# A change to a kernel

A Trainium2 kernel in raw Bass. Each change is traced through the code before it is run; then its result is given, and at the end why.

## The inputs

From the reference program:

~~~python
kernel_name = 'mk_macaron_d1_jaxref_r8_c95df2'
_drawn_inputs = setup_inputs
def setup_inputs(seed: int=0):
    np.random.seed(seed)
    _w = jnp.asarray
    def _L0_attn_setup():
        import jax, jax.numpy as jnp
        import numpy as np
        D = 128
        H = 16
        HD = D // H
        EPS = 1e-06
        def _rmsnorm(x, w):
            xf = x.astype(jnp.float32)
            var = jnp.mean(xf * xf, axis=-1, keepdims=True)
            return (w * (xf * jax.lax.rsqrt(var + EPS))).astype(x.dtype)
        key = jax.random.key(seed)
        ks = jax.random.split(key, 10)
        B, N = (2, 256)
        s = 0.02
        return {'x': jax.random.normal(ks[0], (B, N, D), jnp.float32), 'Wq': jax.random.normal(ks[1], (D, D + H), jnp.float32) * s, 'bq': jnp.zeros((D + H,), jnp.float32), 'Wk': jax.random.normal(ks[2], (D, D), jnp.float32) * s, 'bk': jnp.zeros((D,), jnp.float32), 'Wv': jax.random.normal(ks[3], (D, D), jnp.float32) * s, 'bv': jnp.zeros((D,), jnp.float32), 'Wo': jax.random.normal(ks[4], (D, D), jnp.float32) * s, 'bo': jnp.zeros((D,), jnp.float32), 'qn_w': jnp.ones((HD,), jnp.float32), 'kn_w': jnp.ones((HD,), jnp.float32)}
    _L0_attn_in = _L0_attn_setup()
    def _L0_ffn_setup():
        import jax, jax.numpy as jnp
        import numpy as np
        N_EMBD = 128
        N_STATE = 512
        key = jax.random.key(seed)
        k_x, k_w1, k_b1, k_w2, k_b2 = jax.random.split(key, 5)
        x = jax.random.normal(k_x, (4, 256, N_EMBD), dtype=jnp.float32)
        w1 = jax.random.normal(k_w1, (N_EMBD, N_STATE), dtype=jnp.float32) * (1.0 / np.sqrt(N_EMBD))
        b1 = jax.random.normal(k_b1, (N_STATE,), dtype=jnp.float32) * 0.02
        w2 = jax.random.normal(k_w2, (N_STATE, N_EMBD), dtype=jnp.float32) * (1.0 / np.sqrt(N_STATE))
        b2 = jax.random.normal(k_b2, (N_EMBD,), dtype=jnp.float32) * 0.02
        return {'x': x, 'w1': w1, 'b1': b1, 'w2': w2, 'b2': b2}
    _L0_ffn_in = _L0_ffn_setup()
    _d = {'L0_attn_x': _L0_attn_in['x'], 'L0_attn_Wq': _L0_attn_in['Wq'], 'L0_attn_bq': _L0_attn_in['bq'], 'L0_attn_Wk': _L0_attn_in['Wk'], 'L0_attn_bk': _L0_attn_in['bk'], 'L0_attn_Wv': _L0_attn_in['Wv'], 'L0_attn_bv': _L0_attn_in['bv'], 'L0_attn_Wo': _L0_attn_in['Wo'], 'L0_attn_bo': _L0_attn_in['bo'], 'L0_attn_qn_w': _L0_attn_in['qn_w'], 'L0_attn_kn_w': _L0_attn_in['kn_w'], 'L0_ffn_w1': _L0_ffn_in['w1'], 'L0_ffn_b1': _L0_ffn_in['b1'], 'L0_ffn_w2': _L0_ffn_in['w2'], 'L0_ffn_b2': _L0_ffn_in['b2']}
    _x0 = _d['L0_attn_x']
    _d['L0_attn_x'] = jax.random.normal(jax.random.fold_in(jax.random.key(seed), 1), (2, 1024, 128), dtype=_x0.dtype)
    del _x0
    return _d
def setup_inputs(seed=0):
    import zlib
    import numpy as np
    out = dict(_drawn_inputs(seed))
    spreads = {'L0_attn_bq': (0.0, 0.8),
     'L0_attn_bk': (0.0, 0.8),
     'L0_attn_bv': (0.0, 0.8),
     'L0_attn_bo': (0.0, 0.1),
     'L0_attn_qn_w': (1.0, 0.6),
     'L0_attn_kn_w': (1.0, 0.6)}
    factors = {'L0_attn_Wq': 8.0,
     'L0_attn_Wk': 8.0,
     'L0_attn_Wv': 8.0,
     'L0_attn_Wo': 5.772,
     'L0_ffn_b1': 5.068,
     'L0_ffn_b2': 3.329}
    for name, (base, spread) in spreads.items():
        noise = np.random.default_rng([zlib.crc32(name.encode()), seed]).standard_normal(out[name].shape)
        drawn = base * np.exp(spread * noise) if base else spread * noise
        out[name] = jnp.asarray(drawn.astype(out[name].dtype))
    for name, factor in factors.items():
        out[name] = (out[name] * factor).astype(out[name].dtype)
    return out
~~~

## The kernel

This version passes the check below.

~~~python
from contextlib import ExitStack
import numpy as np
import concourse.bass as bass
from concourse import mybir
F32 = mybir.dt.float32
BF16 = mybir.dt.bfloat16
I32 = mybir.dt.int32
U32 = mybir.dt.uint32
ALU = mybir.AluOpType
ACT = mybir.ActivationFunctionType
AX_X = mybir.AxisListType.X
LN_EPS = 1e-5
RMS_EPS = 1e-6
SHIFT_SAFE = 30.0
def macaron_kernel(nc, x, Wq, bq, Wk, bk, Wv, bv, Wo, bo, qn_w, kn_w, w1, b1, w2, b2, out):
    P = 128
    B, N, D = x.shape
    H = Wq.shape[1] - D
    HD = D // H
    F = w1.shape[1]
    T = B * N // P
    C = B * N // 512
    TC = T // C
    M = F // P
    assert (P, D, HD, TC, T, M) == (128, 128, 8, 4, 16, 4)
    HG = 4
    G = B * H // HG
    GB = G // B
    KT = N // P
    VW = HD + 1
    PAIRS = G // 2
    PROD = 9 * HD
    SH = 96
    ROWS = SH + 6
    STEPS = 2 * KT
    TILES = 2 * STEPS
    BT = 2 * TILES
    SBUF_OF = [0, 1, 2] * ((BT - 4) // 3) + [0, 1, 0, 2]
    PREV = [max([m for m in range(-BT, n) if SBUF_OF[m % BT] == SBUF_OF[n]]) for n in range(BT)]
    FREE3 = 3
    FREE2 = 2
    PB = 8
    ACC = 6
    LOADS = 13
    with ExitStack() as ctx:
        def sb(name, shape, dt=F32):
            return ctx.enter_context(nc.sbuf_tensor(name, shape, dt))
        def sem(name):
            return ctx.enter_context(nc.semaphore(name))
        ps = ctx.enter_context(nc.psum_tensor("ps", [P, 8, 512], F32))
        w1_sb = sb("w1_sb", [P, F])
        w2_sb = sb("w2_sb", [P, M, D])
        wq_sb = sb("wq_sb", [P, D + H])
        wk_sb = sb("wk_sb", [P, D])
        wv_sb = sb("wv_sb", [P, D])
        wo_sb = sb("wo_sb", [P, D])
        vec_rows = sb("vec_rows", [M + 4, P])
        vec_cols = sb("vec_cols", [P, M + 4])
        b1_col = vec_cols[:, 0:M]
        bq_col, bk_col, qn_col, kn_col = (vec_cols[:, M + n:M + n + 1] for n in range(4))
        qs_col = sb("qs_col", [P, 1])
        b2_row = sb("b2_row", [P, D])
        b2h_row = sb("b2h_row", [P, D])
        bo_row = sb("bo_row", [P, D])
        bv_row = sb("bv_row", [P, D])
        bg_row = sb("bg_row", [P, H])
        qn_row = sb("qn_row", [P, HD])
        kn_row = sb("kn_row", [P, HD])
        ident = sb("ident", [P, P])
        head_mean = sb("head_mean", [P, P])
        eps = sb("eps", [P, 1])
        x_in = sb("x_in", [P, T, D])
        x_b = sb("x_b", [P, T, D])
        x_1 = sb("x_1", [P, T, D])
        x_2 = sb("x_2", [P, T, D])
        y_out = x_in
        x_n = sb("x_n", [P, T, D])
        stats = sb("stats", [P, T, 6])
        mean_var = sb("mean_var", [P, T, 2])
        var_eps = sb("var_eps", [P, T])
        minus_half = sb("minus_half", [P, T])
        rstd = sb("rstd", [P, T])
        x_nT = sb("x_nT", [P, T * P])
        oT = x_nT
        qk = sb("qk", [P, C, 2, 512])
        qk_sq = sb("qk_sq", [P, 2, 512])
        qk_ms = sb("qk_ms", [P, C, 2, 512])
        parts = sb("parts", [P, 2, 3, N], BF16)
        v_aug = sb("v_aug", [P, G, KT, HG * VW])
        gate = sb("gate", [P, T, H])
        sig = sb("sig", [P, G, KT, HG])
        r_w = sb("r_w", [P, 4, HD])
        r_col = sb("r_col", [P, 8])
        r_bf = sb("r_bf", [P, 2], BF16)
        r_rows = sb("r_rows", [P, 3, N], BF16)
        flag = sb("flag", [P, 1], I32)
        q_st = [sb(f"q_st{p}", [P, HG, N], BF16) for p in range(2)]
        k_st = [sb(f"k_st{p}", [P, HG, N], BF16) for p in range(2)]
        v_st = [sb(f"v_st{p}", [P, KT, HG * VW]) for p in range(2)]
        probs = sb("probs", [P, PB, 1024])
        hT = probs[:, 0:4, :].rearrange("p (c m) (h n) -> p c (m h) n", c=2, h=2)
        acc_sb = sb("acc_sb", [P, 2, 512])
        r_den = sb("r_den", [P, 4, HG])
        fac = sb("fac", [P, 4, HG])
        o_nat = sb("o_nat", [P, T, D])
        mx = sb("mx", [P, HG * KT])
        mx_n = sb("mx_n", [HG * KT, P])
        mx_r = sb("mx_r", [HG * KT, P])
        mx_parts = sb("mx_parts", [HG * KT, 3, P], BF16)
        m_zero = sb("m_zero", [P, N], BF16)
        part_dram = [nc.dram_tensor(f"part_dram{s}", [B, H, 3, HD, N], BF16, kind="Internal").ap() for s in range(2)]
        m_dram = nc.dram_tensor("m_dram", [G, 3, HG * N], BF16, kind="Internal").ap()
        x_loaded = [sem(f"x_loaded{c}") for c in range(C)]
        w1_loaded = sem("w1_loaded")
        w2_loaded = sem("w2_loaded")
        vec_loaded = sem("vec_loaded")
        vec_psum = sem("vec_psum")
        vec_ready = sem("vec_ready")
        attn_w_loaded = sem("attn_w_loaded")
        rows_loaded = sem("rows_loaded")
        r_w_loaded = sem("r_w_loaded")
        wo_loaded = sem("wo_loaded")
        const_step = sem("const_step")
        consts_ready = sem("consts_ready")
        xb_ready = sem("xb_ready")
        xb2_ready = sem("xb2_ready")
        xb3_ready = sem("xb3_ready")
        stats_ready = [sem(f"stats_ready{k}") for k in range(3)]
        var_ready = sem("var_ready")
        rstd_ready = [sem(f"rstd_ready{k}") for k in range(3)]
        xn_ready = [sem(f"xn_ready{k}") for k in range(3)]
        turned = sem("turned")
        turned_copied = sem("turned_copied")
        h_psum = [sem(f"h_psum{k}") for k in range(2)]
        h_ready = [sem(f"h_ready{k}") for k in range(2)]
        y_psum = [sem(f"y_psum{k}") for k in range(2)]
        y_used = [sem(f"y_used{k}") for k in range(2)]
        dve_step = sem("dve_step")
        qk_psum = sem("qk_psum")
        v_psum = sem("v_psum")
        v_used = sem("v_used")
        gate_psum = sem("gate_psum")
        gate_sum = sem("gate_sum")
        gate_exp = sem("gate_exp")
        sig_ready = sem("sig_ready")
        sq_ready = sem("sq_ready")
        sum_ready = sem("sum_ready")
        ms_psum = sem("ms_psum")
        ms_ready = sem("ms_ready")
        ln_ready = sem("ln_ready")
        r_ready = sem("r_ready")
        parts_ready = sem("parts_ready")
        ones_ready = sem("ones_ready")
        r_known = sem("r_known")
        r_rows_ready = sem("r_rows_ready")
        stacks_clear = sem("stacks_clear")
        parts_stored = sem("parts_stored")
        m_stored = sem("m_stored")
        shift_rows_loaded = sem("shift_rows_loaded")
        ex_loaded = sem("ex_loaded")
        ex_scores = sem("ex_scores")
        ex_max = sem("ex_max")
        ex_mT = sem("ex_mT")
        ex_step = sem("ex_step")
        ex_parts = sem("ex_parts")
        ex_stored = sem("ex_stored")
        stack_loaded = [sem(f"stack_loaded{p}") for p in range(2)]
        stack_used = [sem(f"stack_used{p}") for p in range(2)]
        v_staged = [sem(f"v_staged{p}") for p in range(2)]
        v_st_used = [sem(f"v_st_used{p}") for p in range(2)]
        scores_ready = sem("scores_ready")
        probs_ready = sem("probs_ready")
        pv_done = sem("pv_done")
        acc_copied = sem("acc_copied")
        accT_psum = sem("accT_psum")
        norm_step = sem("norm_step")
        o_ready = sem("o_ready")
        o_psum = sem("o_psum")
        o_used = sem("o_used")
        out_ready = sem("out_ready")
        out_stored = sem("out_stored")
        x_dram = x.rearrange("b (t p) d -> p (b t) d", p=P)
        out_dram = out.rearrange("b (t p) d -> p (b t) d", p=P)
        def chunk(c):
            return slice(c * TC, (c + 1) * TC)
        def cols(c):
            return slice(c * 512, (c + 1) * 512)
        def h_bank(m):
            return ps[:, m % 2, :]
        def t_bank(n):
            return ps[:, 2 + n % 2, :]
        Y_BANK, V_BANK, Q_BANK, GATE_BANK = 4, 5, 6, 0
        def per_head(w):
            return bass.AP(w.tensor, w.offset, [[0, 1], [0, H], [1, HD]])
        block = ctx.enter_context(nc.Block())
        @block.sync
        def _(sp):
            for c in range(C):
                sp.dma_start(x_in[:, chunk(c), :], x_dram[:, chunk(c), :]).then_inc(x_loaded[c], 16)
                if c == 0:
                    sp.dma_start(w1_sb[:], w1).then_inc(w1_loaded, 16)
            sp.dma_start(w2_sb[:], w2.rearrange("(m p) e -> p m e", p=P)).then_inc(w2_loaded, 16)
            sp.dma_start(b2_row[:], b2.partition_broadcast(P)).then_inc(rows_loaded, 16)
            sp.dma_start(bo_row[:], bo.partition_broadcast(P)).then_inc(rows_loaded, 16)
            sp.dma_start(bv_row[:], bv.partition_broadcast(P)).then_inc(attn_w_loaded, 16)
            sp.dma_start(bg_row[:], bq[D:D + H].partition_broadcast(P)).then_inc(attn_w_loaded, 16)
            sp.dma_start(wo_sb[:], Wo).then_inc(wo_loaded, 16)
            for b in range(B):
                for s in range(2):
                    sp.wait_ge(parts_ready, 2 * (2 * b + 1) + s + 1)
                    for part in range(3):
                        sp.dma_start(part_dram[s][b, :, part], parts[:, s, part, :]).then_inc(parts_stored, 16)
            sp.wait_ge(stacks_clear, 1)
            sp.dma_start(m_dram.rearrange("g s (j n) -> (g s j) n", j=HG), m_zero[0:G * 3 * HG, :]).then_inc(m_stored, 16)
            sp.wait_ge(r_rows_ready, 1)
            for p in range(2):
                for j in range(HG):
                    sp.dma_start(q_st[p][SH:SH + 3, j, :], r_rows[0:1, :, :]).then_inc(shift_rows_loaded, 16)
            sp.wait_ge(parts_stored, 16 * 6 * B)
            sp.wait_ge(m_stored, 16)
            sp.wait_ge(shift_rows_loaded, 16 * 2 * HG)
            def load_group(g, p, done):
                q, k = (part_dram[s].rearrange("b (g j) s d t -> (b g) s d j t", j=HG) for s in range(2))
                for i in range(3):
                    for n in range(3):
                        rows = slice(HD * (3 * i + n), HD * (3 * i + n + 1))
                        sp.dma_start(q_st[p][rows, :, :], q[bass.ds(g, 1), i].rearrange("g d j t -> (g d) j t")
                                     ).then_inc(done, 16)
                    rows = slice(3 * HD * i, 3 * HD * (i + 1))
                    sp.dma_start(k_st[p][rows, :, :], k[bass.ds(g, 1)].rearrange("g s d j t -> (g s d) j t")
                                 ).then_inc(done, 16)
                sp.dma_start(q_st[p][SH + 3:SH + 6, :, :].rearrange("s j t -> s (j t)"),
                             m_dram[bass.ds(g, 1)].rearrange("g s n -> (g s) n")).then_inc(done, 16)
            sp.wait_ge(r_known, 1)
            large = sp.value_load(flag[0:1, 0:1], min_val=0, max_val=1)
            with sp.If(large > 0):
                sp.sem_inc(ex_stored, 16)
                with sp.Fori(0, G) as g:
                    sp.wait_ge(ex_parts, g + 1)
                    load_group(g, 0, ex_loaded)
                    sp.wait_ge(ex_parts, g + 2)
                    sp.dma_start(m_dram[bass.ds(g, 1)].rearrange("g s (u n) -> (g u) s n", u=HG * KT),
                                 mx_parts[:]).then_inc(ex_stored, 16)
                sp.wait_ge(ex_stored, 16 * (G + 1))
            with sp.Fori(0, PAIRS) as i:
                for p in range(2):
                    sp.wait_ge(stack_used[p], i + 1)
                    load_group(i * 2 + p, p, stack_loaded[p])
            for c in range(C):
                sp.wait_ge(out_ready, c + 1)
                sp.dma_start(out_dram[:, chunk(c), :], y_out[:, chunk(c), :]).then_inc(out_stored, 16)
            sp.wait_ge(out_stored, 16 * C)
        @block.gpsimd
        def _(pool):
            nc.gpsimd.memset(ident[:], 0.0).then_inc(const_step, 1)
            nc.gpsimd.memset(head_mean[:], 1.0 / HD).then_inc(const_step, 1)
            nc.gpsimd.memset(minus_half[:], -0.5)
            nc.gpsimd.memset(eps[:], RMS_EPS).then_inc(const_step, 1)
            pool.wait_ge(const_step, 3)
            nc.gpsimd.affine_select(out=ident[:], in_=ident[:], compare_op=ALU.not_equal, fill=1.0, base=0,
                                    pattern=[[-1, P]], channel_multiplier=1).then_inc(consts_ready, 1)
            hm = head_mean[:].rearrange("p (h d) -> p h d", d=HD)
            nc.gpsimd.affine_select(out=hm, in_=hm, compare_op=ALU.is_ge, fill=0.0, base=0,
                                    pattern=[[-HD, H], [0, HD]], channel_multiplier=1).then_inc(const_step, 1)
            pool.wait_ge(const_step, 4)
            nc.gpsimd.affine_select(out=hm, in_=hm, compare_op=ALU.is_ge, fill=0.0, base=HD - 1,
                                    pattern=[[HD, H], [0, HD]], channel_multiplier=-1).then_inc(consts_ready, 1)
            def inverse_std(stage, c):
                t = chunk(c)
                pool.wait_ge(stats_ready[stage], c + 1)
                nc.gpsimd.tensor_scalar(var_eps[:, t], mean_var[:, t, 1], LN_EPS, None, ALU.add).then_inc(var_ready, 1)
                pool.wait_ge(var_ready, stage * C + c + 1)
                nc.gpsimd.tensor_tensor(rstd[:, t], var_eps[:, t], minus_half[:, t], ALU.pow
                                        ).then_inc(rstd_ready[stage], 1)
            for c in range(C):
                inverse_std(0, c)
            pool.wait_ge(rows_loaded, 32)
            nc.gpsimd.tensor_scalar(b2h_row[:], b2_row[:], 0.5, None, ALU.mult).then_inc(const_step, 1)
            pool.wait_ge(const_step, 5)
            for c in range(C):
                pool.wait_ge(x_loaded[c], 16)
                nc.gpsimd.tensor_tensor(x_b[:, chunk(c), :], x_in[:, chunk(c), :],
                                        b2h_row[:].unsqueeze(1).to_broadcast([P, TC, D]), ALU.add).then_inc(xb_ready, 1)
            nc.gpsimd.memset(v_aug[:], 1.0).then_inc(ones_ready, 1)
            for p in range(2):
                nc.gpsimd.memset(q_st[p][:].bitcast(U32), 0)
                nc.gpsimd.memset(k_st[p][:].bitcast(U32), 0)
            nc.gpsimd.memset(m_zero[:].bitcast(U32), 0).then_inc(const_step, 1)
            pool.wait_ge(const_step, 6)
            for p in range(2):
                last = nc.gpsimd.memset(k_st[p][SH:ROWS, :, :], 1.0)
            last.then_inc(stacks_clear, 1)
            pool.wait_ge(stacks_clear, 1)
            for c in range(C):
                inverse_std(1, c)
            for c in range(C):
                nc.gpsimd.tensor_tensor(x_b[:, chunk(c), :], x_1[:, chunk(c), :],
                                        bo_row[:].unsqueeze(1).to_broadcast([P, TC, D]), ALU.add).then_inc(xb2_ready, 1)
            pool.wait_ge(v_used, C)
            with pool.Fori(0, PAIRS) as i:
                for p in range(2):
                    pool.wait_ge(v_st_used[p], i + 1)
                    nc.gpsimd.tensor_copy(v_st[p][:], v_aug[:, bass.ds(i * 2 + p, 1)].rearrange("p g k v -> p (g k) v")
                                          ).then_inc(v_staged[p], 1)
            for c in range(C):
                inverse_std(2, c)
            for c in range(C):
                nc.gpsimd.tensor_tensor(x_b[:, chunk(c), :], x_2[:, chunk(c), :],
                                        b2h_row[:].unsqueeze(1).to_broadcast([P, TC, D]), ALU.add).then_inc(xb3_ready, 1)
        @block.scalar
        def _(act):
            for row, vec in ((slice(0, M), b1.rearrange("(m p) -> m p", p=P)), (M, bq[0:D]), (M + 1, bk)):
                rows = vec_rows[row, :] if row == slice(0, M) else vec_rows[row:row + 1, :]
                act.dma_start(rows, vec if row == slice(0, M) else vec.unsqueeze(0)).then_inc(vec_loaded, 16)
            for row, vec in ((M + 2, qn_w), (M + 3, kn_w)):
                act.dma_start(vec_rows[row:row + 1, :].rearrange("o (h d) -> o h d", d=HD), per_head(vec)
                              ).then_inc(vec_loaded, 16)
            act.dma_start(wq_sb[:], Wq).then_inc(attn_w_loaded, 16)
            act.dma_start(wk_sb[:], Wk).then_inc(attn_w_loaded, 16)
            act.dma_start(wv_sb[:], Wv).then_inc(attn_w_loaded, 16)
            act.dma_start(qn_row[:], qn_w.partition_broadcast(P)).then_inc(r_w_loaded, 16)
            act.dma_start(kn_row[:], kn_w.partition_broadcast(P)).then_inc(r_w_loaded, 16)
            def copy_turned(n, dst, c):
                act.wait_ge(turned, n + 1)
                nc.scalar.copy(dst[:, cols(c)], t_bank(n)).then_inc(turned_copied, 1)
            def gelu(f, c):
                if c >= 2:
                    act.wait_ge(y_psum[f], c - 1)
                for m in range(M):
                    act.wait_ge(h_psum[f], M * c + m + 1)
                    nc.scalar.activation(hT[:, c % 2, m, :], h_bank(m), ACT.Gelu,
                                         bias=b1_col[:, m:m + 1]).then_inc(h_ready[f], 1)
            def squares(c):
                for s in range(2):
                    act.wait_ge(sum_ready, 2 * c + s + 1)
                    if c >= 1:
                        act.wait_ge(ms_psum, 2 * c - 1 + s)
                    nc.scalar.activation(qk_sq[:, s, :], qk[:, c, s, :], ACT.Square).then_inc(sq_ready, 1)
            def copy_ms(c):
                for s in range(2):
                    act.wait_ge(ms_psum, 2 * c + s + 1)
                    nc.scalar.copy(qk_ms[:, c, s, :], ps[:, Q_BANK + s, :]).then_inc(ms_ready, 1)
            def inverse_rms(c):
                for s in range(2):
                    act.wait_ge(ms_ready, 2 * c + s + 1)
                    nc.scalar.activation(qk_ms[:, c, s, :], qk_ms[:, c, s, :], ACT.Ln, bias=eps[:, 0:1]
                                         ).then_inc(ln_ready, 1)
                for s in range(2):
                    act.wait_ge(ln_ready, 2 * c + s + 1)
                    nc.scalar.activation(qk_ms[:, c, s, :], qk_ms[:, c, s, :], ACT.Exp, scale=-0.5
                                         ).then_inc(r_ready, 1)
            nc.scalar.preload_act_table(ACT.Gelu)
            copy_turned(0, x_nT, 0)
            copy_turned(1, x_nT, 1)
            act.wait_ge(vec_ready, 1)
            gelu(0, 0)
            copy_turned(2, x_nT, 2)
            gelu(0, 1)
            gelu(0, 2)
            copy_turned(3, x_nT, 0)
            squares(0)
            copy_turned(4, x_nT, 3)
            gelu(0, 3)
            copy_ms(0)
            copy_turned(5, x_nT, 1)
            squares(1)
            copy_ms(1)
            act.wait_ge(consts_ready, 2)
            nc.scalar.preload_act_table_set("natural_log_exp_and_others")
            inverse_rms(0)
            copy_turned(6, x_nT, 2)
            inverse_rms(1)
            squares(2)
            copy_ms(2)
            copy_turned(7, x_nT, 3)
            squares(3)
            copy_ms(3)
            inverse_rms(2)
            inverse_rms(3)
            act.wait_ge(gate_sum, 1)
            nc.scalar.activation(gate[:], gate[:], ACT.Exp, scale=-1.0).then_inc(gate_exp, 1)
            act.wait_ge(v_used, C)
            act.wait_ge(gate_sum, 1)
            act.sem_inc(probs_ready, FREE3)
            def exp_tiles(i, first, last):
                for n in range(first, last):
                    act.wait_ge(scores_ready, i * BT + n + 1)
                    act.wait_ge(pv_done, i * (BT // 2) + n // 2 + 1)
                    b = SBUF_OF[n]
                    nc.scalar.activation(probs[:, n % PB, :], ps[:, 2 * b:2 * b + 2, :].rearrange("p b n -> p (b n)"),
                                         ACT.Exp).then_inc(probs_ready, 1)
            with act.Fori(0, PAIRS) as i:
                exp_tiles(i, 0, BT)
            for c in range(C):
                copy_turned(8 + c, oT, c)
            nc.scalar.preload_act_table(ACT.Gelu)
            copy_turned(12, x_nT, 0)
            copy_turned(13, x_nT, 1)
            gelu(1, 0)
            copy_turned(14, x_nT, 2)
            gelu(1, 1)
            gelu(1, 2)
            copy_turned(15, x_nT, 3)
            gelu(1, 3)
        @block.vector
        def _(dve):
            count = [0]
            def done(ins):
                count[0] += 1
                ins.then_inc(dve_step, 1)
                dve.wait_ge(dve_step, count[0])
            def token_stats(stage, src, c):
                for t in range(c * TC, (c + 1) * TC):
                    last = nc.vector.bn_stats(stats[:, t, :], src[:, t, :])
                done(last)
                for t in range(c * TC, (c + 1) * TC):
                    last = nc.vector.bn_aggr(mean_var[:, t, :], stats[:, t, :])
                last.then_inc(stats_ready[stage], 1)
            def normalise(stage, src, c):
                dve.wait_ge(rstd_ready[stage], c + 1)
                dve.wait_ge(stats_ready[stage], c + 1)
                for t in range(c * TC, (c + 1) * TC):
                    last = nc.vector.tensor_scalar(x_n[:, t, :], src[:, t, :], mean_var[:, t, 0:1], rstd[:, t:t + 1],
                                                   ALU.subtract, ALU.mult)
                last.then_inc(xn_ready[stage], 1)
            for c in range(C):
                if c == 2:
                    dve.wait_ge(vec_psum, 1)
                    nc.vector.tensor_copy(vec_cols[:], ps[:, 7, 0:M + 4]).then_inc(vec_ready, 1)
                dve.wait_ge(x_loaded[c], 16)
                token_stats(0, x_in, c)
                if c >= 1:
                    normalise(0, x_in, c - 1)
            normalise(0, x_in, C - 1)
            dve.wait_ge(r_w_loaded, 16 * 2)
            dve.wait_ge(vec_ready, 1)
            done(nc.vector.tensor_scalar(qs_col[:], qn_col, float(HD) ** -0.5, None, ALU.mult))
            done(nc.vector.tensor_tensor(r_w[:, 0, :], qn_row[:], kn_row[:], ALU.mult))
            done(nc.vector.tensor_scalar(r_w[:, 1, :], r_w[:, 0, :], -1.0, None, ALU.mult))
            done(nc.vector.tensor_tensor(r_w[:, 2, :], r_w[:, 0, :], r_w[:, 1, :], ALU.max))
            done(nc.vector.reduce_max(r_col[:, 0:1], r_w[:, 2, :], AX_X))
            done(nc.vector.tensor_scalar(r_col[:, 1:2], r_col[:, 0:1], -float(HD) ** 0.5, None, ALU.mult))
            nc.vector.tensor_scalar(flag[:], r_col[:, 1:2], -SHIFT_SAFE, None, ALU.is_lt).then_inc(r_known, 1)
            done(nc.vector.tensor_copy(r_bf[:, 0:1], r_col[:, 1:2]))
            done(nc.vector.tensor_tensor(r_col[:, 2:3], r_col[:, 1:2], r_bf[:, 0:1], ALU.subtract))
            done(nc.vector.tensor_copy(r_bf[:, 1:2], r_col[:, 2:3]))
            done(nc.vector.tensor_tensor(r_col[:, 3:4], r_col[:, 2:3], r_bf[:, 1:2], ALU.subtract))
            for s, part in enumerate((r_bf[0:1, 0:1], r_bf[0:1, 1:2], r_col[0:1, 3:4])):
                last = nc.vector.tensor_copy(r_rows[0:1, s, :], part.to_broadcast([1, N]))
            last.then_inc(r_rows_ready, 1)
            def ffn_sum(c):
                dve.wait_ge(xb_ready, c + 1)
                dve.wait_ge(y_psum[0], c + 1)
                ins = nc.vector.scalar_tensor_tensor(
                    out=x_1[:, chunk(c), :].rearrange("p t d -> p (t d)"), in0=ps[:, Y_BANK, :], scalar=0.5,
                    in1=x_b[:, chunk(c), :].rearrange("p t d -> p (t d)"), op0=ALU.mult, op1=ALU.add)
                ins.then_inc(y_used[0], 1)
                dve.wait_ge(y_used[0], c + 1)
                token_stats(1, x_1, c)
            def qkv_sum(c):
                for s, b_col in ((0, bq_col), (1, bk_col)):
                    dve.wait_ge(qk_psum, 2 * c + s + 1)
                    nc.vector.tensor_scalar(qk[:, c, s, :], ps[:, Q_BANK + s, :], b_col, None,
                                            ALU.add).then_inc(sum_ready, 1)
                dve.wait_ge(v_psum, c + 1)
                for tl in range(TC):
                    b, kt = divmod(c * TC + tl, KT)
                    last = nc.vector.tensor_tensor(
                        v_aug[:, b * GB:(b + 1) * GB, kt, :].rearrange("p g (j v) -> p g j v", v=VW)[:, :, :, 0:HD],
                        ps[:, V_BANK, tl * D:(tl + 1) * D].rearrange("p (g j d) -> p g j d", j=HG, d=HD),
                        bv_row[:].rearrange("p (g j d) -> p g j d", j=HG, d=HD), ALU.add)
                last.then_inc(v_used, 1)
            def split(c):
                if c * 512 % N == 0 and c > 0:
                    dve.wait_ge(parts_stored, 16 * 6 * (c * 512 // N))
                at = slice(c * 512 % N, c * 512 % N + 512)
                for s, w_col in ((0, qs_col[:, 0:1]), (1, kn_col)):
                    dve.wait_ge(r_ready, 2 * c + s + 1)
                    x = qk[:, c, s, :]
                    done(nc.vector.scalar_tensor_tensor(out=x, in0=x, scalar=w_col, in1=qk_ms[:, c, s, :],
                                                        op0=ALU.mult, op1=ALU.mult))
                    done(nc.vector.tensor_copy(parts[:, s, 0, at], x))
                    done(nc.vector.tensor_tensor(x, x, parts[:, s, 0, at], ALU.subtract))
                    done(nc.vector.tensor_copy(parts[:, s, 1, at], x))
                    nc.vector.tensor_tensor(parts[:, s, 2, at], x, parts[:, s, 1, at],
                                            ALU.subtract).then_inc(parts_ready, 1)
            ffn_sum(0)
            normalise(1, x_1, 0)
            ffn_sum(1)
            dve.wait_ge(attn_w_loaded, 16 * 5)
            dve.wait_ge(ones_ready, 1)
            qkv_sum(0)
            normalise(1, x_1, 1)
            ffn_sum(2)
            qkv_sum(1)
            normalise(1, x_1, 2)
            ffn_sum(3)
            qkv_sum(2)
            normalise(1, x_1, 3)
            split(0)
            qkv_sum(3)
            split(1)
            dve.wait_ge(gate_psum, 1)
            nc.vector.tensor_tensor(gate[:], ps[:, GATE_BANK, 0:T * H].rearrange("p (t h) -> p t h", h=H),
                                    bg_row[:].unsqueeze(1).to_broadcast([P, T, H]), ALU.add).then_inc(gate_sum, 1)
            split(2)
            split(3)
            dve.wait_ge(gate_exp, 1)
            done(nc.vector.tensor_scalar(gate[:], gate[:], 1.0, None, ALU.add))
            for b in range(B):
                last = nc.vector.reciprocal(
                    sig[:, b * GB:(b + 1) * GB, :, :],
                    gate[:, b * KT:(b + 1) * KT, :].rearrange("p t (g j) -> p g t j", j=HG))
            last.then_inc(sig_ready, 1)
            dve.wait_ge(r_known, 1)
            large = dve.value_load(flag[0:1, 0:1], min_val=0, max_val=1)
            U = HG * KT
            with dve.If(large > 0):
                dve.sem_inc(ex_parts, 1)
                with dve.Fori(0, G) as g:
                    for u in range(U):
                        dve.wait_ge(ex_scores, g * U + u + 1)
                        nc.vector.reduce_max(mx[:, u:u + 1], ps[:, 2 * (u % 2):2 * (u % 2) + 2, :]
                                             .rearrange("p b n -> p (b n)"), AX_X).then_inc(ex_max, 1)
                    dve.wait_ge(ex_mT, g + 1)
                    nc.vector.tensor_scalar(mx_n[:], ps[0:U, 4, 0:P], -1.0, None, ALU.mult).then_inc(ex_step, 1)
                    dve.wait_ge(ex_step, g * 4 + 1)
                    dve.wait_ge(ex_stored, g * 16 + 16)
                    nc.vector.tensor_copy(mx_parts[:, 0, :], mx_n[:]).then_inc(ex_step, 1)
                    dve.wait_ge(ex_step, g * 4 + 2)
                    nc.vector.tensor_tensor(mx_r[:], mx_n[:], mx_parts[:, 0, :], ALU.subtract).then_inc(ex_step, 1)
                    dve.wait_ge(ex_step, g * 4 + 3)
                    nc.vector.tensor_copy(mx_parts[:, 1, :], mx_r[:]).then_inc(ex_step, 1)
                    dve.wait_ge(ex_step, g * 4 + 4)
                    nc.vector.tensor_tensor(mx_parts[:, 2, :], mx_r[:], mx_parts[:, 1, :],
                                            ALU.subtract).then_inc(ex_parts, 1)
            dve.wait_ge(sig_ready, 1)
            dve.sem_inc(o_ready, FREE2)
            def finish(b, i, k):
                half = k % 2
                bank = ACC + half
                item = (b * (GB // 2) + i) * 4 + k
                g = b * GB + i * 2 + k // 2
                heads = bass.ds((i * 2 + k // 2) * (HG * HD), HG * HD)
                dve.wait_ge(pv_done, item * KT + KT + PB // 2)
                nc.vector.tensor_copy(acc_sb[:, half, :], ps[:, bank, :]).then_inc(acc_copied, 1)
                dve.wait_ge(accT_psum, item + 1)
                rows = ps[:, bank, :].rearrange("p (t j v) -> p t j v", j=HG, v=32)
                nc.vector.reciprocal(r_den[:], rows[:, :, :, HD]).then_inc(norm_step, 1)
                dve.wait_ge(norm_step, item * 2 + 1)
                nc.vector.tensor_tensor(fac[:], r_den[:], sig[:, bass.ds(g, 1), 4 * half:4 * half + 4, :]
                                        .rearrange("p g t j -> p (g t) j"), ALU.mult).then_inc(norm_step, 1)
                dve.wait_ge(norm_step, item * 2 + 2)
                nc.vector.tensor_tensor(
                    o_nat[:, bass.ds(b * KT + 4 * half, 4), heads].rearrange("p t (j d) -> p t j d", d=HD),
                    rows[:, :, :, 0:HD], fac[:].unsqueeze(3).to_broadcast([P, 4, HG, HD]),
                    ALU.mult).then_inc(o_ready, 1)
            with dve.Fori(0, B) as b:
                with dve.Fori(0, GB // 2) as i:
                    for k in range(4):
                        finish(b, i, k)
            def o_sum(c):
                dve.wait_ge(xb2_ready, c + 1)
                dve.wait_ge(o_psum, c + 1)
                nc.vector.tensor_tensor(x_2[:, chunk(c), :].rearrange("p t d -> p (t d)"), ps[:, V_BANK, :],
                                        x_b[:, chunk(c), :].rearrange("p t d -> p (t d)"), ALU.add).then_inc(o_used, 1)
                dve.wait_ge(o_used, c + 1)
                token_stats(2, x_2, c)
            o_sum(0)
            for c in range(1, C):
                o_sum(c)
                normalise(2, x_2, c - 1)
            normalise(2, x_2, C - 1)
            for c in range(C):
                dve.wait_ge(xb3_ready, c + 1)
                dve.wait_ge(y_psum[1], c + 1)
                nc.vector.scalar_tensor_tensor(
                    out=y_out[:, chunk(c), :].rearrange("p t d -> p (t d)"), in0=ps[:, Y_BANK, :], scalar=0.5,
                    in1=x_b[:, chunk(c), :].rearrange("p t d -> p (t d)"), op0=ALU.mult, op1=ALU.add
                ).then_inc(out_ready, 1)
        @block.tensor
        def _(pe):
            def turn_chunk(n, src, c):
                if n >= 2:
                    pe.wait_ge(turned_copied, n - 1)
                for tl in range(TC):
                    last = nc.tensor.transpose(t_bank(n)[:, tl * P:(tl + 1) * P], src[:, c * TC + tl, :], ident[:])
                last.then_inc(turned, 1)
            def turn_xn(n, stage, c):
                pe.wait_ge(xn_ready[stage], c + 1)
                turn_chunk(n, x_n, c)
            def ffn_in(f, n, c):
                pe.wait_ge(turned_copied, n + 1)
                for m in range(M):
                    if M * c + m >= 2:
                        pe.wait_ge(h_ready[f], M * c + m - 1)
                    nc.tensor.matmul(h_bank(m), w1_sb[:, m * P:(m + 1) * P], x_nT[:, cols(c)],
                                     start=True, stop=True).then_inc(h_psum[f], 1)
            def ffn_out(f, c, used):
                pe.wait_ge(h_ready[f], M * (c + 1))
                if c >= 1:
                    pe.wait_ge(used, c)
                for tl in range(TC):
                    for m in range(M):
                        last = nc.tensor.matmul(ps[:, Y_BANK, tl * D:(tl + 1) * D],
                                                hT[:, c % 2, m, tl * P:(tl + 1) * P],
                                                w2_sb[:, m, :], start=(m == 0), stop=(m == M - 1))
                last.then_inc(y_psum[f], 1)
            def qkv(n, c):
                pe.wait_ge(turned_copied, n + 1)
                for s, w in ((0, wq_sb[:, 0:D]), (1, wk_sb[:])):
                    if c >= 1:
                        pe.wait_ge(ms_ready, 2 * c - 1 + s)
                    nc.tensor.matmul(ps[:, Q_BANK + s, :], w, x_nT[:, cols(c)], start=True, stop=True
                                     ).then_inc(qk_psum, 1)
                if c >= 1:
                    pe.wait_ge(v_used, c)
                for tl in range(TC):
                    t = c * TC + tl
                    last = nc.tensor.matmul(ps[:, V_BANK, tl * D:(tl + 1) * D], x_nT[:, t * P:(t + 1) * P], wv_sb[:],
                                            start=True, stop=True)
                last.then_inc(v_psum, 1)
            def mean_squares(c):
                for s in range(2):
                    pe.wait_ge(sq_ready, 2 * c + s + 1)
                    nc.tensor.matmul(ps[:, Q_BANK + s, :], head_mean[:], qk_sq[:, s, :], start=True, stop=True
                                     ).then_inc(ms_psum, 1)
            pe.wait_ge(consts_ready, 1)
            turn_xn(0, 0, 0)
            pe.wait_ge(vec_loaded, 16 * 5)
            nc.tensor.transpose(ps[:, 7, 0:M + 4], vec_rows[:], ident[0:M + 4, 0:M + 4]).then_inc(vec_psum, 1)
            turn_xn(1, 0, 1)
            pe.wait_ge(w1_loaded, 16)
            ffn_in(0, 0, 0)
            turn_xn(2, 0, 2)
            ffn_in(0, 1, 1)
            pe.wait_ge(w2_loaded, 16)
            ffn_out(0, 0, y_used[0])
            ffn_in(0, 2, 2)
            turn_xn(3, 1, 0)
            ffn_out(0, 1, y_used[0])
            pe.wait_ge(attn_w_loaded, 16 * 5)
            pe.wait_ge(vec_ready, 1)
            qkv(3, 0)
            turn_xn(4, 0, 3)
            ffn_in(0, 4, 3)
            pe.wait_ge(consts_ready, 2)
            mean_squares(0)
            turn_xn(5, 1, 1)
            ffn_out(0, 2, y_used[0])
            qkv(5, 1)
            mean_squares(1)
            turn_xn(6, 1, 2)
            ffn_out(0, 3, y_used[0])
            qkv(6, 2)
            turn_xn(7, 1, 3)
            mean_squares(2)
            qkv(7, 3)
            pe.wait_ge(h_ready[0], M * C)
            for t in range(T):
                last = nc.tensor.matmul(ps[:, GATE_BANK, t * H:(t + 1) * H], x_nT[:, t * P:(t + 1) * P],
                                        wq_sb[:, D:D + H], start=True, stop=True)
            last.then_inc(gate_psum, 1)
            mean_squares(3)
            pe.wait_ge(y_used[0], C)
            pe.wait_ge(v_used, C)
            pe.wait_ge(turned_copied, 2 * C)
            pe.wait_ge(ms_ready, 2 * C)
            pe.wait_ge(gate_sum, 1)
            pe.wait_ge(r_known, 1)
            large = pe.value_load(flag[0:1, 0:1], min_val=0, max_val=1)
            U = HG * KT
            with pe.If(large > 0):
                pe.sem_inc(ex_max, 2)
                with pe.Fori(0, G) as g:
                    pe.wait_ge(ex_loaded, g * (16 * LOADS) + 16 * LOADS)
                    for u in range(U):
                        j, qt = divmod(u, KT)
                        pe.wait_ge(ex_max, g * U + u + 1)
                        for h in range(2):
                            last = nc.tensor.matmul(ps[:, 2 * (u % 2) + h, :], q_st[0][0:ROWS, j, qt * P:(qt + 1) * P],
                                                    k_st[0][0:ROWS, j, h * 512:(h + 1) * 512], start=True, stop=True)
                        last.then_inc(ex_scores, 1)
                    pe.wait_ge(ex_max, g * U + U + 2)
                    nc.tensor.transpose(ps[0:U, 4, 0:P], mx[:], ident[:]).then_inc(ex_mT, 1)
                pe.wait_ge(ex_parts, G + 1)
            pe.sem_inc(pv_done, PB // 2)
            for p in range(2):
                pe.sem_inc(stack_used[p], 1)
                pe.sem_inc(v_st_used[p], 1)
            def scores(i, n, wait=True):
                p, m = divmod(n % BT, TILES)
                step, jj = divmod(m, 2)
                half, kt = divmod(step, KT)
                if m == 0:
                    pe.wait_ge(stack_loaded[p], (i + n // BT) * (16 * LOADS) + 16 * LOADS)
                pe.wait_ge(probs_ready, i * BT + (n - n % BT) + PREV[n % BT] + 1 + FREE3)
                for u in range(2):
                    j = 2 * jj + u
                    last = nc.tensor.matmul(ps[:, 2 * SBUF_OF[n % BT] + u, :],
                                            k_st[p][0:ROWS, j, kt * P:(kt + 1) * P],
                                            q_st[p][0:ROWS, j, half * 512:(half + 1) * 512], start=True, stop=True)
                last.then_inc(scores_ready, 1)
                if m == TILES - 1:
                    pe.wait_ge(scores_ready, i * BT + n + 1)
                    pe.sem_inc(stack_used[p], 1)
            def weighted(i, s):
                p, step = divmod(s, STEPS)
                half, kt = divmod(step, KT)
                if step == 0:
                    pe.wait_ge(v_staged[p], i + 1)
                if kt == 0:
                    pe.wait_ge(o_ready, i * 4 + 2 * p + half + 1)
                pe.wait_ge(probs_ready, i * BT + 2 * s + 2 + FREE3)
                for j in range(HG):
                    last = nc.tensor.matmul(ps[32 * j:32 * j + VW, ACC + half, :],
                                            v_st[p][:, kt, j * VW:(j + 1) * VW],
                                            probs[:, (2 * s + j // 2) % PB, (j % 2) * 512:(j % 2 + 1) * 512],
                                            start=(kt == 0), stop=(kt == KT - 1))
                last.then_inc(pv_done, 1)
            def turn(i, k):
                half = k % 2
                pe.wait_ge(acc_copied, i * 4 + k + 1)
                for t in range(4):
                    last = nc.tensor.transpose(ps[:, ACC + half, t * P:(t + 1) * P],
                                               acc_sb[:, half, t * P:(t + 1) * P], ident[:])
                last.then_inc(accT_psum, 1)
            def iteration(i, final):
                for s in range(2 * STEPS):
                    if not (final and 2 * s + 4 >= BT):
                        scores(i, 2 * s + 4)
                    weighted(i, s)
                    if s == STEPS - 1 or s == 2 * STEPS - 1:
                        pe.wait_ge(pv_done, i * (2 * STEPS) + s + 1 + PB // 2)
                        pe.sem_inc(v_st_used[s // STEPS], 1)
                    if not (final and 2 * s + 5 >= BT):
                        scores(i, 2 * s + 5)
                    if s % KT == 1 and s > KT:
                        turn(i, s // KT - 1)
                turn(i, 3)
            for n in range(4):
                scores(0, n)
            with pe.Fori(0, PAIRS - 1) as i:
                iteration(i, False)
            iteration(PAIRS - 1, True)
            pe.wait_ge(wo_loaded, 16)
            pe.wait_ge(o_ready, 2 * G + FREE2)
            def project(c):
                pe.wait_ge(turned_copied, 2 * C + c + 1)
                if c >= 1:
                    pe.wait_ge(o_used, c)
                for tl in range(TC):
                    t = c * TC + tl
                    last = nc.tensor.matmul(ps[:, V_BANK, tl * D:(tl + 1) * D], oT[:, t * P:(t + 1) * P], wo_sb[:],
                                            start=True, stop=True)
                last.then_inc(o_psum, 1)
            turn_chunk(8, o_nat, 0)
            turn_chunk(9, o_nat, 1)
            project(0)
            turn_chunk(10, o_nat, 2)
            project(1)
            turn_chunk(11, o_nat, 3)
            project(2)
            turn_xn(12, 2, 0)
            project(3)
            turn_xn(13, 2, 1)
            ffn_in(1, 12, 0)
            turn_xn(14, 2, 2)
            ffn_in(1, 13, 1)
            ffn_out(1, 0, out_ready)
            ffn_in(1, 14, 2)
            turn_xn(15, 2, 3)
            ffn_out(1, 1, out_ready)
            ffn_in(1, 15, 3)
            ffn_out(1, 2, out_ready)
            ffn_out(1, 3, out_ready)
_INS = ["L0_attn_x", "L0_attn_Wq", "L0_attn_bq", "L0_attn_Wk", "L0_attn_bk", "L0_attn_Wv", "L0_attn_bv",
        "L0_attn_Wo", "L0_attn_bo", "L0_attn_qn_w", "L0_attn_kn_w", "L0_ffn_w1", "L0_ffn_b1", "L0_ffn_w2",
        "L0_ffn_b2"]
_OUTS = [((2, 1024, 128), "float32")]
def kernel(**inputs):
    import numpy as _np
    import concourse.bacc as _bacc
    from concourse import mybir as _mybir
    from concourse.bass_utils import run_bass_kernel_spmd as _run
    nc = _bacc.Bacc("TRN2", target_bir_lowering=False, num_devices=1)
    arrays, args = {}, []
    for name in _INS:
        a = _np.ascontiguousarray(inputs[name])
        arrays[f"in_{name}"] = a
        args.append(nc.dram_tensor(f"in_{name}", a.shape, _mybir.dt.from_np(a.dtype), kind="ExternalInput").ap())
    for i, (shape, dtype) in enumerate(_OUTS):
        dt = _mybir.dt.from_np(_np.dtype(dtype))
        args.append(nc.dram_tensor(f"out_{i}", shape, dt, kind="ExternalOutput").ap())
    macaron_kernel(nc, *args)
    r = _run(nc, [arrays], core_ids=[0])
    got = tuple(r.results[0][f"out_{i}"] for i in range(len(_OUTS)))
    return got[0]
~~~

## The check

Each version is built for the chip and then run in the instruction-level simulator with its race detector on. The run must end, and the outputs must be finite and agree with the reference within bounds. A version can fail by a data race, a semaphore race, a deadlock, NaN or inf, wrong values, a read of memory that it has not written, or a refusal by the build. The simulator fills memory that was never written with NaN and refuses most reads of bytes that still belong to an earlier tile.

## Change 1, to the kernel above

~~~diff
--- before.py
+++ after.py
@@ -11,6 +11,7 @@
 AX_X = mybir.AxisListType.X
 LN_EPS = 1e-5
 RMS_EPS = 1e-6
+ONES = 0x3F803F80
 SHIFT_SAFE = 30.0
 def macaron_kernel(nc, x, Wq, bq, Wk, bk, Wv, bv, Wo, bo, qn_w, kn_w, w1, b1, w2, b2, out):
     P = 128
@@ -205,7 +206,7 @@
             sp.dma_start(bv_row[:], bv.partition_broadcast(P)).then_inc(attn_w_loaded, 16)
             sp.dma_start(bg_row[:], bq[D:D + H].partition_broadcast(P)).then_inc(attn_w_loaded, 16)
             sp.dma_start(wo_sb[:], Wo).then_inc(wo_loaded, 16)
-            for b in range(B):
+            def store_parts(b):
                 for s in range(2):
                     sp.wait_ge(parts_ready, 2 * (2 * b + 1) + s + 1)
                     for part in range(3):
@@ -216,7 +217,7 @@
             for p in range(2):
                 for j in range(HG):
                     sp.dma_start(q_st[p][SH:SH + 3, j, :], r_rows[0:1, :, :]).then_inc(shift_rows_loaded, 16)
-            sp.wait_ge(parts_stored, 16 * 6 * B)
+            store_parts(0)
             sp.wait_ge(m_stored, 16)
             sp.wait_ge(shift_rows_loaded, 16 * 2 * HG)
             def load_group(g, p, done):
@@ -234,6 +235,8 @@
             sp.wait_ge(r_known, 1)
             large = sp.value_load(flag[0:1, 0:1], min_val=0, max_val=1)
             with sp.If(large > 0):
+                store_parts(1)
+                sp.wait_ge(parts_stored, 16 * 6 * B)
                 sp.sem_inc(ex_stored, 16)
                 with sp.Fori(0, G) as g:
                     sp.wait_ge(ex_parts, g + 1)
@@ -242,9 +245,15 @@
                     sp.dma_start(m_dram[bass.ds(g, 1)].rearrange("g s (u n) -> (g u) s n", u=HG * KT),
                                  mx_parts[:]).then_inc(ex_stored, 16)
                 sp.wait_ge(ex_stored, 16 * (G + 1))
-            with sp.Fori(0, PAIRS) as i:
+            sp.wait_ge(parts_stored, 16 * 6)
+            for p in range(2):
+                load_group(p, p, stack_loaded[p])
+            with sp.If(large < 1):
+                store_parts(1)
+            sp.wait_ge(parts_stored, 16 * 6 * B)
+            with sp.Fori(1, PAIRS) as i:
                 for p in range(2):
-                    sp.wait_ge(stack_used[p], i + 1)
+                    sp.wait_ge(stack_used[p], i)
                     load_group(i * 2 + p, p, stack_loaded[p])
             for c in range(C):
                 sp.wait_ge(out_ready, c + 1)
@@ -286,13 +295,15 @@
                 nc.gpsimd.memset(q_st[p][:].bitcast(U32), 0)
                 nc.gpsimd.memset(k_st[p][:].bitcast(U32), 0)
             nc.gpsimd.memset(m_zero[:].bitcast(U32), 0).then_inc(const_step, 1)
-            pool.wait_ge(const_step, 6)
-            for p in range(2):
-                last = nc.gpsimd.memset(k_st[p][SH:ROWS, :, :], 1.0)
-            last.then_inc(stacks_clear, 1)
-            pool.wait_ge(stacks_clear, 1)
             for c in range(C):
                 inverse_std(1, c)
+                if c == 0:
+                    pool.wait_ge(const_step, 6)
+                    pool.wait_ge(rstd_ready[1], 1)
+                    for p in range(2):
+                        last = nc.gpsimd.memset(k_st[p][SH:ROWS, :, :].bitcast(U32), ONES)
+                    last.then_inc(stacks_clear, 1)
+                    pool.wait_ge(stacks_clear, 1)
             for c in range(C):
                 nc.gpsimd.tensor_tensor(x_b[:, chunk(c), :], x_1[:, chunk(c), :],
                                         bo_row[:].unsqueeze(1).to_broadcast([P, TC, D]), ALU.add).then_inc(xb2_ready, 1)
@@ -625,6 +636,8 @@
                     pe.wait_ge(sq_ready, 2 * c + s + 1)
                     nc.tensor.matmul(ps[:, Q_BANK + s, :], head_mean[:], qk_sq[:, s, :], start=True, stop=True
                                      ).then_inc(ms_psum, 1)
+            for p in range(2):
+                pe.sem_inc(v_st_used[p], 1)
             pe.wait_ge(consts_ready, 1)
             turn_xn(0, 0, 0)
             pe.wait_ge(vec_loaded, 16 * 5)
@@ -685,9 +698,6 @@
                     nc.tensor.transpose(ps[0:U, 4, 0:P], mx[:], ident[:]).then_inc(ex_mT, 1)
                 pe.wait_ge(ex_parts, G + 1)
             pe.sem_inc(pv_done, PB // 2)
-            for p in range(2):
-                pe.sem_inc(stack_used[p], 1)
-                pe.sem_inc(v_st_used[p], 1)
             def scores(i, n, wait=True):
                 p, m = divmod(n % BT, TILES)
                 step, jj = divmod(m, 2)
~~~

### Trace

1. Hunks in order.
 - New constant `ONES = 0x3F803F80`.
 - The sync loop over `b` becomes `store_parts(b)`, touching `parts`, `part_dram`, `parts_ready` and `parts_stored`.
 - `sp.wait_ge(parts_stored, 16 * 6 * B)` gives way to `store_parts(0)`.
 - The `large > 0` branch gains `store_parts(1)` and the wait for 192.
 - The first pair of `load_group` calls leaves the loop. A second `If(large < 1)` stores batch 1. The loop starts at 1 and waits for `stack_used[p] >= i`.
 - On gpsimd the memset of `k_st` rows 96..101 moves after `inverse_std(1, 0)` and is written as U32.
 - On tensor the `v_st_used` increments move to the top, and the initial `stack_used` increments go.

2. Constant operand. `k_st[p][SH:ROWS, :, :].bitcast(U32)` turns 4096 bf16 per row into 2048 words. The word 0x3F803F80 holds bf16 1.0 twice. Could an fp32 immediate round it? The Trainium skill's page on DVE scalar operands says an instruction immediate is fp32; it does not say how a gpsimd memset carries its value. The number lies between 2^29 and 2^30, where the fp32 spacing is 64. Its low seven bits are zero, so it is a multiple of 128 and exact in fp32. Raw or through fp32, the bytes are the same. Start partition 96 and the word alignment are legal.

3. Memset order on gpsimd. The zero memsets of `q_st` and `k_st` precede the `m_zero` memset, which raises `const_step` to 6. Earlier increments are three memsets, one `affine_select` and `b2h_row`: five, so 6 needs `m_zero`. Do the ones land over finished zeros? Partitions 96..101 belong to core 6 in both instructions, so no other core's share is involved, and each core takes its instructions in order. `pool.wait_ge(const_step, 6)` stands in front as well. `stacks_clear` is then raised by the last of the two ones memsets, and sync waits for it before any DMA into the stacks.

4. Does the later `stacks_clear` close a cycle? It now needs `stats_ready[1] >= 1`, from `ffn_sum(0)` on vector. That needs `xb_ready >= 1`, which gpsimd raises earlier, and `y_psum[0] >= 1`, from `ffn_out(0, 0)`. Its inputs `w1_sb`, `w2_sb`, the `x_in` chunks and the rows are all issued by sync before its wait on `stacks_clear`. `ffn_sum(0)` needs nothing of the stacks. Vector raises `r_rows_ready` and `r_known` before `ffn_sum(0)`. `var_ready` reaches 5 for stage 1 chunk 0 as before, and `rstd_ready[1] >= 1` is met by gpsimd itself. No cycle.

5. `store_parts(0)`. It waits for `parts_ready` 3 and 4, which `split(1)` supplies after `split(0)` supplied 1 and 2. Six DMAs add 96 to `parts_stored`. `split(2)` waits for 96 before overwriting `parts`. Could batch 1's DMAs help meet 96? They wait for `parts_ready` 7, raised by `split(3)`, after that wait on vector. So 96 means all six of batch 0, and the reads are over when `split(2)` writes.

6. Path with `large == 0`. Sync passes `m_stored`, the shift rows and `r_known`, skips the first `If`, and waits for `parts_stored >= 96`. `load_group(0, 0, ...)` and `load_group(1, 1, ...)` read groups 0 and 1. With G = 8 and GB = 4 both lie in batch 0, whose stores have landed. Then `store_parts(1)` writes `part_dram[s][1, ...]` while those loads may still run. Do the addresses meet? Batch 1 is the second half of each DRAM tensor and the loads stay in the first; they are disjoint. `m_dram` was complete at `m_stored`. Batch 1 is waited for at 192 before groups 2..7 are loaded; groups 4..7 need it.

7. Path with `large == 1`. `store_parts(1)` and the wait for 192 come first, so `load_group(g, 0, ex_loaded)` for g = 0..7 sees both batches. `parts_ready` 7 and 8 come from vector before it reaches its own `If`, so nothing waits backwards. The second `If(large < 1)` is skipped, so batch 1 is stored once and the count stays 192. The branches cover 0 and 1, the limits given to `value_load`.

8. The removed `stack_used` increment also told sync that the tensor engine had left the maximum pass. What now holds back `load_group(0, 0, stack_loaded[0])` from overwriting `q_st[0]` and `k_st[0]`? For g = 7 sync waits for `ex_parts >= 9`. Vector raises that after `ex_mT >= 8`, which the tensor engine raises after `ex_max` covers every score of group 7; each `ex_max` follows `ex_scores` from the reading matmul. Then `sp.wait_ge(ex_stored, 16 * (G + 1))` means the last `m_dram` store has landed. Both hazards are closed.

9. Counts in the main loop. `scores` raises `stack_used[p]` once per pair at `m == TILES - 1`, after waiting for its own `scores_ready`. Old: initial 1, wait i + 1. New: initial 0, wait i.
 - i = 1 waits for 1: pair 0 at n = 31 for p = 0, n = 63 for p = 1.
 - i = 2 waits for 2.
 - i = 3 waits for 3, the last; the fourth increment is unused.
 `stack_loaded[p]` gains 208 per load (13 DMAs), and the tensor engine waits for 208, 416, 624, 832. A load for i = 1 starts only after pair 0's scores waited for the full 208, so its partial counts cannot satisfy an earlier wait. The prefetch at n = 64 waits for 416, and `stack_used[0]` was raised at n = 31. No stall.

10. Early `v_st_used`. Gpsimd waits for `v_used >= C` before its loop, so `v_aug` is complete. `v_st[0]` and `v_st[1]` are touched only by that copy and by `weighted`, which waits for `v_staged`. The second copy waits for 2, raised after `pv_done` shows the first use finished. The early 1 exposes nothing.

11. Early loads against the tensor engine. `scores(0, 0)` still follows its waits on `y_used`, `v_used`, `turned_copied`, `ms_ready` and `gate_sum`, so its PSUM banks are as free as before. Rows 72..95 are zero, 96..98 come from the shift DMAs, 99..101 from `m_dram`, and 96..101 of `k_st` are ones; every row of 0..101 is written before `stack_loaded`. `bass.ds(g, 1)` now gets a Python integer for g, a plain start value; `i` as a bare wait value is the same kind of expression as `i + 1`.

12. No fault was found. The riskiest access is the ungated first load of the stacks, closed by `sp.wait_ge(ex_stored, 16 * (G + 1))` after `ex_parts` on one path and by `stacks_clear` with `parts_stored >= 96` on the other. The residual doubt is the builder's treatment of integer starts and of the U32 value. The forecast is that the version should pass.

Verdict before the run: it passes the check (chance of passing: 88 in 100).

### Result

The version passed the check.

## Why change 1 passed

A near version failed with a data race:

~~~text
RaceCondition: Serialization hazard (Pool instruction with Q7 core 6 writing SBUF partitions 96-111 then Pool instruction with Q7 core 0 writing SBUF partitions 96-111): the earlier instruction is Pool instruction #33 and engine Pool is only synchronized with Pool instructions through #32 when the current instruction issues; two Q7 cores both reading, or both writing, the same 16 SBUF partitions at the same time can corrupt data and hang the Pool engine (seen on trn2 hardware). Make the Pool engine wait for the earlier instruction's completion before it issues the current one.
Earlier instruction:
[cut]
~~~

From that version to this one:

~~~diff
--- before.py
+++ after.py
@@ -300,4 +300,5 @@
                 if c == 0:
                     pool.wait_ge(const_step, 6)
+                    pool.wait_ge(rstd_ready[1], 1)
                     for p in range(2):
                         last = nc.gpsimd.memset(k_st[p][SH:ROWS, :, :].bitcast(U32), ONES)
~~~

The deciding rule comes from the message and the settled fact that a Pool compute instruction counts its Q7 cores from the operand's start partition. Two Q7 cores must not both write the same 16 partitions without a completed wait or an explicit drain between the instructions.

Change 1 puts the ones memset, `k_st[p][SH:ROWS, :, :].bitcast(U32)`, directly behind `inverse_std(1, 0)`. That memset starts at partition 96, so core 0 writes its six rows, 96-101, in the group 96-111. The preceding ALU.pow `tensor_tensor` into `rstd[:, t]` starts at partition 0, so core 6 writes those same partitions.

`pool.wait_ge(const_step, 6)` covers only the work up to the `m_zero` memset. The `var_ready` wait covers the `tensor_scalar`. Only `pool.wait_ge(rstd_ready[1], 1)` covers the pow.

The near version lacks just that line. Its message names core 6 writing 96-111 and then core 0, with Pool synchronised one instruction short. The earlier instruction is cut from the message, but the pow is the only Pool instruction in front of the memset that no wait there covers, and the added wait is raised by it alone.

In the starting kernel the memset came directly after `pool.wait_ge(const_step, 6)`, with no compute between. On leaving the block, `pool.wait_ge(stacks_clear, 1)` guards `inverse_std(1, 1)`. The two ones memsets start alike, so core 0 serves both.

On a chip. No chip run of this version is shown, and a pass in the simulator leaves that open.

The trace in hindsight. The forecast was right, but the place most at risk was closed by a wrong reason.

Step 3 is false where it says "Partitions 96..101 belong to core 6 in both instructions, so no other core's share is involved": in the ones memset, which starts at 96, they belong to core 0. Its fallback, `pool.wait_ge(const_step, 6)`, does order the zero memsets, but not the pow that now stands between.

Step 4 treats `rstd_ready[1] >= 1` only as a possible cycle and never gives it its purpose. Step 12 therefore names another access as the riskiest.

The counts 96, 192, 208 and 416 hold on recounting. The pass settles the doubts about integer starts and the U32 value for the build and simulator only.

To carry over. When a Pool instruction whose operand starts above partition 0 is moved behind another Pool instruction, count the Q7 cores from each operand's start.
